# A change to a kernel

A Trainium2 kernel in raw Bass. Each change is traced through the code before it is run; then its result is given, and at the end why.

## The inputs

The reference program's inputs, by name, type and shape:

~~~text
L0_attn_x: float32 [2, 4096, 256]
L0_attn_time_mix_k: float32 [256]
L0_attn_time_mix_v: float32 [256]
L0_attn_time_mix_r: float32 [256]
L0_attn_W_k: float32 [256, 256]
L0_attn_W_v: float32 [256, 256]
L0_attn_W_r: float32 [256, 256]
L0_attn_W_o: float32 [256, 256]
L0_attn_time_decay: float32 [256]
L0_attn_time_first: float32 [256]
L0_ffn_w1_w: float32 [1024, 256]
L0_ffn_w1_s: float32 [1024]
L0_ffn_w2_w: float32 [1024, 256]
L0_ffn_w2_s: float32 [1024]
L0_ffn_h1_w: float32 [1024, 1024]
L0_ffn_h1_s: float32 [1024]
L0_ffn_h2_w: float32 [1024, 1024]
L0_ffn_h2_s: float32 [1024]
L0_ffn_w3_w: float32 [256, 1024]
L0_ffn_w3_s: float32 [256]
~~~

## The kernel

This version passes the check below.

~~~python
from contextlib import ExitStack
import numpy as np
import concourse.bass as bass
from concourse import mybir
F32 = mybir.dt.float32
F32R = mybir.dt.float32r
I32 = mybir.dt.int32
ALU = mybir.AluOpType
ACT = mybir.ActivationFunctionType
AX_X = mybir.AxisListType.X
P = 128
LN_EPS = 1e-5
WKV_EPS = 1e-9
CLAMP = 30.0
LOWEST = float(np.finfo(np.float32).min)
RSQRT_SEED = 0x5F3759DF
NEWTON_STEPS = 3
LOW_BITS = 0xFFF
def stand_alone(eng, spare):
    eng.sem_inc(spare, 1)
class Tally:
    def __init__(self, ctx, nc, name, per, unit=1):
        self.sem = ctx.enter_context(nc.semaphore(name))
        self.per, self.unit = per, unit
    def start(self, eng):
        eng.sem_inc(self.sem, self.per * self.unit)
    def wait(self, eng, tile, k=None):
        k = self.per if k is None else k
        eng.wait_ge(self.sem, tile * (self.per * self.unit) + (self.per + k) * self.unit)
    def add(self, instruction):
        instruction.then_inc(self.sem, self.unit)
        return instruction
class Chain:
    def __init__(self, ctx, nc, name, eng, per):
        self.sem = ctx.enter_context(nc.semaphore(name))
        self.eng, self.per, self.n = eng, per, 0
    def link(self, instruction):
        instruction.then_inc(self.sem, 1)
        self.n += 1
    def wait(self, tile):
        self.eng.wait_ge(self.sem, tile * self.per + self.n)
    def done(self, instruction, tile):
        self.link(instruction)
        self.wait(tile)
    def end_tile(self):
        assert self.n == self.per, (self.n, self.per)
        self.n = 0
def build(nc, x, vectors, w_mix, w_ffn, s3, out):
    n_seq, T, D = x.shape
    DC = D // P
    H = 1024
    HC = H // P
    TILE = 512
    SEG = TILE // n_seq
    HALVES = SEG // P
    NB = TILE // P
    NT = T // SEG
    SW = DC * TILE
    W12, HH, W3 = DC * H, HC * H, HC * D
    assert vectors.shape[1] == 5 * DC + 4 * HC and w_ffn.shape[1] == 2 * W12 + 2 * HH + W3
    x_tiles = x.rearrange("n (i h p) d -> n i p h d", h=HALVES, p=P)
    out_tiles = out.rearrange("n (i h p) d -> n i p h d", h=HALVES, p=P)
    with ExitStack() as ctx:
        def sb(name, shape, dt=F32):
            return ctx.enter_context(nc.sbuf_tensor(name, shape, dt))
        def overlay(name, shape, dt):
            with nc.sbuf_tensor(name, shape, dt) as t:
                return t
        def tally(name, per, unit=1):
            return Tally(ctx, nc, name, per, unit)
        NW = 2 * W12 + 2 * HH + W3
        w_raw = overlay("w_raw", [P, NW], F32)
        w_rnd = sb("w_rnd", [P, NW], F32R)
        wm = sb("wm", [P, 4, DC, D])
        x_in = sb("x_in", [P, NB, D])
        norm = sb("norm", [P, NB * D])
        seq = sb("seq", [P, DC, n_seq, SEG + 1])
        mix_k = sb("mix_k", [P, DC, TILE])
        mix_v = sb("mix_v", [P, DC, TILE])
        mix_r = sb("mix_r", [P, DC, TILE])
        x2_hi = overlay("x2_hi", [P, DC, TILE], F32R)
        k_sb = sb("k_sb", [P, DC, TILE])
        x2_lo = overlay("x2_lo", [P, DC, TILE], F32R)
        r_sb = sb("r_sb", [P, DC, TILE])
        v_sb = sb("v_sb", [P, DC, TILE])
        x1_next = sb("x1_next", [P, NB, D])
        x1 = sb("x1", [P, NB, D])
        check = overlay("check", [P, 2 * W12 // 2], I32)
        ha_hi = sb("ha_hi", [P, HC, TILE], F32R)
        ha_lo = sb("ha_lo", [P, HC, TILE], F32R)
        hb_hi = sb("hb_hi", [P, HC, TILE], F32R)
        hb_lo = sb("hb_lo", [P, HC, TILE], F32R)
        vec = sb("vec", [P, vectors.shape[1]])
        s3_row = sb("s3_row", [P, D])
        ident = sb("ident", [P, P])
        carry_x = sb("carry_x", [P, DC, n_seq, 1])
        carry_p = sb("carry_p", [P, DC, n_seq, 1])
        carry_q = sb("carry_q", [P, DC, n_seq, 1])
        stats = sb("stats", [P, NB, 6])
        moments = sb("moments", [P, NB, 2])
        var = sb("var", [P, NB])
        shifted = sb("shifted", [P, NB], I32)
        rstd = sb("rstd", [P, NB])
        newton = sb("newton", [P, 2, NB])
        inexact = sb("inexact", [P, 1])
        ones = sb("ones", [P, 1])
        general = sb("general", [1, 1], I32)
        F = [ctx.enter_context(nc.psum_tensor(f"ffn{i}", [P, 512], F32)) for i in range(4)]
        A = [ctx.enter_context(nc.psum_tensor(f"att{i}", [P, 512], F32)) for i in range(4)]
        PAIRS = [(F[2], F[3]), (F[0], F[1]), (A[0], A[1]), (A[2], A[3])]
        KVR_BANK = [A[2], A[3], A[0], A[1], A[2], A[3]]
        tmk, tmv, tmr, decay, first = (vec[:, DC * j:DC * (j + 1)] for j in range(5))
        s1, s2, sh1, sh2 = (vec[:, 5 * DC + HC * j:5 * DC + HC * (j + 1)] for j in range(4))
        norm_tok = norm[:].rearrange("p (b d) -> p b d", b=NB)
        norm_ch = norm[:].rearrange("p (c t) -> p c t", c=DC)
        out_tok = mix_v[:].rearrange("p c t -> p (c t)").rearrange("p (b d) -> p b d", b=NB)
        def by_seq(ap):
            return ap.rearrange("p c (n t) -> p c n t", n=n_seq)
        now, before = seq[:, :, :, 1:], seq[:, :, :, 0:SEG]
        def ffn_weights(w):
            a = 0
            parts = []
            for n, c in ((W12, DC), (W12, DC), (HH, HC), (HH, HC), (W3, HC)):
                parts.append(w[:, a:a + n].rearrange("p (c o) -> p c o", c=c))
                a += n
            return parts
        ld_const = ctx.enter_context(nc.semaphore("ld_const"))
        ld_w = ctx.enter_context(nc.semaphore("ld_w"))
        setup_pool = ctx.enter_context(nc.semaphore("setup_pool"))
        setup_dve = ctx.enter_context(nc.semaphore("setup_dve"))
        setup_ident = ctx.enter_context(nc.semaphore("setup_ident"))
        spare = ctx.enter_context(nc.semaphore("spare"))
        flag_sum = ctx.enter_context(nc.semaphore("flag_sum"))
        flag_set = ctx.enter_context(nc.semaphore("flag_set"))
        rounded = ctx.enter_context(nc.semaphore("rounded"))
        rounded_dve = ctx.enter_context(nc.semaphore("rounded_dve"))
        ld_x = tally("ld_x", n_seq, 16)
        st_out = tally("st_out", n_seq, 16)
        pe_xT, pe_kvr, pe_wo, pe_x2T = (tally(n, k) for n, k in (("pe_xT", DC), ("pe_kvr", 3 * DC), ("pe_wo", 2), ("pe_x2T", DC)))
        pe_ab, pe_h1, pe_h2, pe_w3 = (tally(n, k) for n, k in (("pe_ab", 2 * HC), ("pe_h1", HC), ("pe_h2", HC), ("pe_w3", 2)))
        act_x, act_kvr, act_exp, act_x2 = (tally(n, k) for n, k in (("act_x", 4), ("act_kvr", 3 * DC), ("act_exp", 5), ("act_x2", DC)))
        act_silu, act_hi, act_hi1, act_h1, act_hi2, act_h2 = (tally(n, HC) for n in ("act_silu", "act_hi", "act_hi1", "act_h1", "act_hi2", "act_h2"))
        dve_seed1, dve_seed2, dve_norm1, dve_norm2 = (tally(n, k) for n, k in (("dve_seed1", 1), ("dve_seed2", 1), ("dve_norm1", NB), ("dve_norm2", NB)))
        dve_mix, dve_pre, dve_q, dve_y, dve_x1, dve_x2 = (tally(n, k) for n, k in (
            ("dve_mix", 3 * DC), ("dve_pre", 4), ("dve_q", 1), ("dve_y", 1), ("dve_x1", 2), ("dve_x2", DC)))
        dve_prod, dve_lo, dve_lo1, dve_lo2, dve_fin = (tally(n, k) for n, k in (
            ("dve_prod", HC), ("dve_lo", HC), ("dve_lo1", HC), ("dve_lo2", HC), ("dve_fin", 2)))
        pool_rs1, pool_rs2, pool_num, pool_out, pool_x1 = (tally(n, k) for n, k in (
            ("pool_rs1", 1), ("pool_rs2", 1), ("pool_num", 1), ("pool_out", 2), ("pool_x1", 1)))
        block = ctx.enter_context(nc.Block())
        @block.sync
        def _(sp):
            for t in (ld_x, st_out):
                t.start(sp)
            def load_x(t):
                dve_x1.wait(sp, t - 1)
                for n in range(n_seq):
                    ld_x.add(sp.dma_start(x_in[:, HALVES * n:HALVES * (n + 1), :], x_tiles[n, t]))
            def store(i):
                for j in range(2):
                    pool_out.wait(sp, i, j + 1)
                    st_out.add(sp.dma_start(out_tiles[j, i], out_tok[:, HALVES * j:HALVES * (j + 1), :]))
            load_x(0)
            sp.dma_start(vec[:], vectors).then_inc(ld_const, 16)
            sp.dma_start(wm[:], w_mix).then_inc(ld_const, 16)
            sp.dma_start(s3_row[:], s3.broadcast_to([P, D])).then_inc(ld_const, 16)
            a = 0
            for n in (W12, W12, HH, HH, W3):
                sp.dma_start(w_raw[:, a:a + n], w_ffn[:, a:a + n]).then_inc(ld_w, 16)
                a += n
            with sp.Fori(0, NT - 1) as i:
                load_x(i + 1)
                store(i)
            store(NT - 1)
            st_out.wait(sp, NT - 1)
        @block.tensor
        def _(pe):
            for t in (pe_xT, pe_kvr, pe_wo, pe_x2T, pe_ab, pe_h1, pe_h2, pe_w3):
                t.start(pe)
            def transpose_x(t):
                dve_norm1.wait(pe, t)
                for c in range(DC):
                    for b in range(NB):
                        mm = pe.transpose(A[c][:, b * P:(b + 1) * P], norm_tok[:, b, c * P:(c + 1) * P], ident[:])
                    pe_xT.add(mm)
            def project(t):
                for j in range(3 * DC):
                    which, e = divmod(j, DC)
                    src = (mix_k, mix_v, mix_r)[which]
                    dve_mix.wait(pe, t, j // DC * DC + DC)
                    if j >= 4:
                        act_kvr.wait(pe, t, j - 3)
                    for c in range(DC):
                        mm = pe.matmul(KVR_BANK[j][:], wm[:, which, c, e * P:(e + 1) * P], src[:, c, :],
                                       start=(c == 0), stop=(c == DC - 1))
                    pe_kvr.add(mm)
            def project_out(t):
                dve_y.wait(pe, t)
                for b in range(NB):
                    for c in range(DC):
                        mm = pe.matmul(A[b // 2][:, (b % 2) * D:(b % 2 + 1) * D], v_sb[:, c, b * P:(b + 1) * P],
                                       wm[:, 3, c, :], start=(c == 0), stop=(c == DC - 1))
                    if b % 2:
                        pe_wo.add(mm)
            def transpose_x2(t):
                dve_norm2.wait(pe, t)
                for c in range(DC):
                    for b in range(NB):
                        mm = pe.transpose(A[2 + c][:, b * P:(b + 1) * P], norm_tok[:, b, c * P:(c + 1) * P], ident[:])
                    pe_x2T.add(mm)
            def mlp(exact):
                w1, w2, wh1, wh2, w3 = ffn_weights(w_rnd if exact else w_raw)
                def act(ap):
                    return ap if exact else ap.bitcast(F32)
                def gate(i):
                    dve_x2.wait(pe, i)
                    if exact:
                        pe.wait_ge(rounded, 2)
                    for m in range(HC):
                        if m == 1:
                            dve_fin.wait(pe, i - 1)
                        if m >= 4:
                            dve_lo.wait(pe, i, m - 3)
                        for w, bank in zip((w1, w2), PAIRS[m % 4]):
                            for c in range(DC):
                                pe.matmul(bank[:], w[:, c, m * P:(m + 1) * P], act(x2_hi[:, c, :]), start=(c == 0), stop=False)
                                mm = pe.matmul(bank[:], w[:, c, m * P:(m + 1) * P], act(x2_lo[:, c, :]), start=False, stop=(c == DC - 1))
                            pe_ab.add(mm)
                def hidden(i, w, hi, lo, ready, before_, evacuated, done, chunks):
                    for m in chunks:
                        if m < 4:
                            tally_, k = before_(m)
                            tally_.wait(pe, i, k)
                        else:
                            evacuated.wait(pe, i, m - 3)
                        for c in range(HC):
                            if m == 0 and c + 1 > before_(0)[1]:
                                ready.wait(pe, i, c + 1)
                            pe.matmul(F[m % 4][:], w[:, c, m * P:(m + 1) * P], act(hi[:, c, :]), start=(c == 0), stop=False)
                            mm = pe.matmul(F[m % 4][:], w[:, c, m * P:(m + 1) * P], act(lo[:, c, :]), start=False, stop=(c == HC - 1))
                        done.add(mm)
                def hidden1(i, chunks):
                    if exact and 0 in chunks:
                        pe.wait_ge(rounded_dve, 1)
                    hidden(i, wh1, ha_hi, ha_lo, dve_lo, lambda m: (dve_lo, 6), dve_lo1, pe_h1, chunks)
                def hidden2(i, chunks):
                    if exact and 0 in chunks:
                        pe.wait_ge(rounded_dve, 2)
                    hidden(i, wh2, hb_hi, hb_lo, dve_lo1, lambda m: (dve_lo1, m + 5), dve_lo2, pe_h2, chunks)
                def last(i):
                    if exact:
                        pe.wait_ge(rounded_dve, 3)
                    dve_lo2.wait(pe, i, 6)
                    for b in range(NB):
                        bank = F[b // 2][:, (b % 2) * D:(b % 2 + 1) * D]
                        for c in range(HC):
                            if b == 0 and c >= 6:
                                dve_lo2.wait(pe, i, c + 1)
                            pe.matmul(bank, act(ha_hi[:, c, b * P:(b + 1) * P]), w3[:, c, :], start=(c == 0), stop=False)
                            mm = pe.matmul(bank, act(ha_lo[:, c, b * P:(b + 1) * P]), w3[:, c, :], start=False, stop=(c == HC - 1))
                        if b % 2:
                            pe_w3.add(mm)
                with pe.Fori(0, NT - 1) as i:
                    gate(i)
                    hidden1(i, [0])
                    transpose_x(i + 1)
                    hidden1(i, [1, 2])
                    project(i + 1)
                    hidden1(i, range(3, HC))
                    hidden2(i, range(4))
                    project_out(i + 1)
                    hidden2(i, range(4, HC))
                    transpose_x2(i + 1)
                    last(i)
                i = NT - 1
                gate(i)
                hidden1(i, range(HC))
                hidden2(i, range(HC))
                last(i)
            pe.wait_ge(setup_pool, 1)
            transpose_x(0)
            pe.wait_ge(ld_const, 16 * 3)
            project(0)
            project_out(0)
            transpose_x2(0)
            pe.wait_ge(setup_dve, 3)
            pe.matmul(F[0][0:1, 0:1], inexact[:], ones[:], start=True, stop=True).then_inc(flag_sum, 1)
            pe.wait_ge(flag_set, 1)
            flag = pe.value_load(general[0:1, 0:1], min_val=0, max_val=LOW_BITS * P)
            with pe.If(flag > 0):
                mlp(exact=False)
            with pe.Else():
                mlp(exact=True)
        @block.scalar
        def _(act):
            for t in (act_x, act_kvr, act_exp, act_x2, act_silu, act_hi, act_hi1, act_h1, act_hi2, act_h2):
                t.start(act)
            def copy_x(t):
                pool_num.wait(act, t - 1)
                act_x.wait(act, t - 1)
                act_x.add(act.activation(seq[:, :, :, 0:1], carry_x[:], ACT.Copy))
                for c in range(DC):
                    pe_xT.wait(act, t, c + 1)
                    act_x.add(act.activation(now[:, c], A[c][:].rearrange("p (n t) -> p n t", n=n_seq), ACT.Copy))
                act_x.wait(act, t, 3)
                act_x.add(act.activation(carry_x[:], seq[:, :, :, SEG:SEG + 1], ACT.Copy))
            def copy_kvr(t):
                for j in range(3 * DC):
                    which, e = divmod(j, DC)
                    pe_kvr.wait(act, t, j + 1)
                    act_kvr.add(act.activation((k_sb, v_sb, r_sb)[which][:, e, :], KVR_BANK[j][:], ACT.Copy))
            def exps(t):
                for k, (ap, sign) in enumerate(((mix_r, -1.0), (norm_ch, 1.0), (mix_v, 1.0), (mix_k, -1.0))):
                    if k == 0:
                        dve_pre.wait(act, t)
                    act_exp.add(act.activation(ap[:], ap[:], ACT.Exp, scale=sign))
                act_kvr.wait(act, t)
                act_exp.add(act.activation(r_sb[:], r_sb[:], ACT.Exp, scale=-1.0))
            def round_x2(t):
                for c in range(DC):
                    pe_x2T.wait(act, t, c + 1)
                    act_x2.add(act.activation(x2_hi[:, c, :], A[2 + c][:], ACT.Copy))
            def gate(i):
                def silu(m):
                    pe_ab.wait(act, i, 2 * m + 1)
                    if m >= 2:
                        dve_prod.wait(act, i, m - 1)
                    act_silu.add(act.activation(mix_k[:, m % 2, :], PAIRS[m % 4][0][:], ACT.Silu, scale=s1[:, m:m + 1]))
                def hi(m):
                    dve_prod.wait(act, i, m + 1)
                    act_hi.add(act.activation(ha_hi[:, m, :], PAIRS[m % 4][1][:], ACT.Copy))
                for m in range(HC):
                    silu(m)
                    if m:
                        hi(m - 1)
                hi(HC - 1)
            def gelu(i, m, scale, ready, hi, hi_done, done):
                ready.wait(act, i, m + 1)
                hi_done.add(act.activation(hi[:, m, :], F[m % 4][:], ACT.Gelu, scale=scale[:, m:m + 1]))
                hi_done.wait(act, i, m + 1)
                done.add(act.activation(F[m % 4][:], F[m % 4][:], ACT.Gelu, scale=scale[:, m:m + 1]))
            def gelu1(i, m):
                gelu(i, m, sh1, pe_h1, hb_hi, act_hi1, act_h1)
            def gelu2(i, m):
                gelu(i, m, sh2, pe_h2, ha_hi, act_hi2, act_h2)
            act.wait_ge(setup_pool, 2)
            copy_x(0)
            copy_kvr(0)
            exps(0)
            round_x2(0)
            act.wait_ge(flag_set, 1)
            flag = act.value_load(general[0:1, 0:1], min_val=0, max_val=LOW_BITS * P)
            with act.If(flag == 0):
                for j in range(2):
                    act.activation(w_rnd[:, j * W12:(j + 1) * W12], w_raw[:, j * W12:(j + 1) * W12], ACT.Copy).then_inc(rounded, 1)
            with act.Fori(0, NT - 1) as i:
                gate(i)
                gelu1(i, 0)
                copy_x(i + 1)
                gelu1(i, 1)
                gelu1(i, 2)
                copy_kvr(i + 1)
                gelu1(i, 3)
                exps(i + 1)
                for m in range(4, HC):
                    gelu1(i, m)
                for m in range(HC):
                    gelu2(i, m)
                round_x2(i + 1)
            i = NT - 1
            gate(i)
            for m in range(HC):
                gelu1(i, m)
            for m in range(HC):
                gelu2(i, m)
        @block.vector
        def _(dve):
            chain = Chain(ctx, nc, "dve_chain", dve, 41)
            for t in (dve_seed1, dve_seed2, dve_norm1, dve_norm2, dve_mix, dve_pre, dve_q, dve_y, dve_x1, dve_x2,
                      dve_prod, dve_lo, dve_lo1, dve_lo2, dve_fin):
                t.start(dve)
            def statistics(t, src, seed):
                chain.wait(t)
                for b in range(NB):
                    chain.link(dve.bn_stats(stats[:, b, :], src[:, b, :]))
                chain.wait(t)
                stand_alone(dve, spare)
                for b in range(NB):
                    chain.link(dve.bn_aggr(moments[:, b, :], stats[:, b, :]))
                chain.wait(t)
                chain.done(dve.tensor_scalar(var[:], moments[:, :, 1], LN_EPS, None, ALU.add), t)
                chain.done(dve.tensor_scalar(shifted[:], var[:].bitcast(I32), 1, None, ALU.arith_shift_right), t)
                seed.add(dve.tensor_scalar(rstd[:].bitcast(I32), shifted[:], -1.0, float(RSQRT_SEED), ALU.mult, ALU.add))
            def normalise(t, src, refined, done):
                refined.wait(dve, t)
                for b in range(NB):
                    done.add(dve.tensor_scalar(norm_tok[:, b, :], src[:, b, :], moments[:, b, 0:1], rstd[:, b:b + 1],
                                               ALU.subtract, ALU.mult))
            def ln1_statistics(t):
                ld_x.wait(dve, t)
                statistics(t, x_in, dve_seed1)
            def ln1(t):
                normalise(t, x_in, pool_rs1, dve_norm1)
            def mix(t):
                act_x.wait(dve, t)
                st_out.wait(dve, t - 2)
                dve_prod.wait(dve, t - 1)
                chain.done(dve.tensor_tensor(by_seq(norm_ch), now, before, ALU.subtract), t)
                for dst, tm in ((mix_k, tmk), (mix_v, tmv), (mix_r, tmr)):
                    for c in range(DC):
                        dve_mix.add(dve.scalar_tensor_tensor(
                            by_seq(dst[:])[:, c], by_seq(norm_ch)[:, c], tm[:, c:c + 1], before[:, c], ALU.mult, ALU.add))
            def running_max(t):
                act_kvr.wait(dve, t, DC)
                dve_mix.wait(dve, t)
                chain.done(dve.tensor_copy(seq[:, :, :, 0:1], carry_p[:]), t)
                for c in range(DC):
                    for n in range(n_seq):
                        chain.link(dve.tensor_tensor_scan(
                            now[:, c, n, :], decay[:, c:c + 1].broadcast_to([P, SEG]), by_seq(k_sb[:])[:, c, n, :],
                            carry_p[:, c, n, :], ALU.add, ALU.max))
                chain.wait(t)
                chain.link(dve.tensor_copy(carry_p[:], seq[:, :, :, SEG:SEG + 1]))
            def exponents(t):
                k4 = by_seq(k_sb[:])
                pe_kvr.wait(dve, t, DC)
                for c in range(DC):
                    chain.link(dve.scalar_tensor_tensor(by_seq(mix_k[:])[:, c], k4[:, c], first[:, c:c + 1], before[:, c], ALU.add, ALU.subtract))
                for c in range(DC):
                    chain.link(dve.scalar_tensor_tensor(by_seq(norm_ch)[:, c], before[:, c], decay[:, c:c + 1], k4[:, c], ALU.add, ALU.subtract))
                chain.wait(t)
                pe_kvr.wait(dve, t, 2 * DC)
                dve_pre.add(dve.tensor_scalar(mix_v[:], mix_k[:], 0.0, -CLAMP, ALU.min, ALU.max))
                dve_pre.wait(dve, t, 1)
                dve_pre.add(dve.tensor_scalar(mix_k[:], mix_k[:], 0.0, CLAMP, ALU.max, ALU.min))
                pe_kvr.wait(dve, t, 3 * DC)
                dve_pre.add(dve.tensor_scalar(mix_r[:], norm_ch, 0.0, CLAMP, ALU.max, ALU.min))
                dve_pre.wait(dve, t, 3)
                dve_pre.add(dve.tensor_scalar(norm_ch, norm_ch, 0.0, -CLAMP, ALU.min, ALU.max))
            def recurrence(t):
                act_exp.wait(dve, t, 2)
                chain.done(dve.tensor_tensor(mix_r[:], mix_r[:], v_sb[:], ALU.mult), t)
                chain.link(dve.tensor_copy(seq[:, :, :, 0:1], carry_q[:]))
                for c in range(DC):
                    for n in range(n_seq):
                        chain.link(dve.tensor_tensor_scan(
                            now[:, c, n, :], by_seq(norm_ch)[:, c, n, :], by_seq(mix_r[:])[:, c, n, :],
                            carry_q[:, c, n, :], ALU.mult, ALU.add))
                chain.wait(t)
                dve_q.add(dve.tensor_copy(carry_q[:], seq[:, :, :, SEG:SEG + 1]))
            def denominator(t):
                act_exp.wait(dve, t)
                chain.done(dve.scalar_tensor_tensor(k_sb[:], mix_k[:], WKV_EPS, mix_v[:], ALU.add, ALU.add), t)
                chain.done(dve.scalar_tensor_tensor(r_sb[:], r_sb[:], 1.0, k_sb[:], ALU.add, ALU.mult), t)
            def invert(t, c):
                chain.link(dve.reciprocal(k_sb[:, c, :], r_sb[:, c, :]))
            def weigh(t):
                pool_num.wait(dve, t)
                chain.wait(t)
                dve_y.add(dve.tensor_tensor(v_sb[:], mix_r[:], k_sb[:], ALU.mult))
            def residual(t):
                pool_x1.wait(dve, t - 1)
                for j in range(2):
                    pe_wo.wait(dve, t, j + 1)
                    dve_x1.add(dve.tensor_tensor(x1_next[:, 2 * j:2 * j + 2, :], A[j][:].rearrange("p (b d) -> p b d", b=2),
                                                 x_in[:, 2 * j:2 * j + 2, :], ALU.add))
            def ln2_statistics(t):
                dve_x1.wait(dve, t)
                statistics(t, x1_next, dve_seed2)
            def ln2(t):
                normalise(t, x1_next, pool_rs2, dve_norm2)
            def rest_x2(t):
                for c in range(DC):
                    act_x2.wait(dve, t, c + 1)
                    dve_x2.add(dve.tensor_tensor(x2_lo[:, c, :], A[2 + c][:], x2_hi[:, c, :].bitcast(F32), ALU.subtract))
            def prod(i, m):
                act_silu.wait(dve, i, m + 1)
                pe_ab.wait(dve, i, 2 * m + 2)
                b = PAIRS[m % 4][1]
                dve_prod.add(dve.scalar_tensor_tensor(b[:], b[:], s2[:, m:m + 1], mix_k[:, m % 2, :], ALU.mult, ALU.mult))
            def lo(i, m):
                act_hi.wait(dve, i, m + 1)
                dve_lo.add(dve.tensor_tensor(ha_lo[:, m, :], PAIRS[m % 4][1][:], ha_hi[:, m, :].bitcast(F32), ALU.subtract))
            def lo1(i, m):
                act_h1.wait(dve, i, m + 1)
                dve_lo1.add(dve.tensor_tensor(hb_lo[:, m, :], F[m % 4][:], hb_hi[:, m, :].bitcast(F32), ALU.subtract))
            def lo2(i, m):
                act_h2.wait(dve, i, m + 1)
                dve_lo2.add(dve.tensor_tensor(ha_lo[:, m, :], F[m % 4][:], ha_hi[:, m, :].bitcast(F32), ALU.subtract))
            def finish(i):
                st_out.wait(dve, i - 1)
                for j in range(2):
                    pe_w3.wait(dve, i, j + 1)
                    dve_fin.add(dve.tensor_tensor(out_tok[:, 2 * j:2 * j + 2, :], F[j][:].rearrange("p (b d) -> p b d", b=2),
                                                  s3_row[:].rearrange("p (a d) -> p a d", a=1).broadcast_to([P, 2, D]), ALU.mult))
            dve.memset(ones[:], 1.0).then_inc(setup_dve, 1)
            ln1_statistics(0)
            ln1(0)
            dve.wait_ge(ld_const, 16 * 3)
            dve.wait_ge(setup_pool, 2)
            mix(0)
            running_max(0)
            exponents(0)
            recurrence(0)
            denominator(0)
            for c in range(DC):
                invert(0, c)
            weigh(0)
            residual(0)
            ln2_statistics(0)
            ln2(0)
            rest_x2(0)
            chain.end_tile()
            w_bits = w_raw[:].bitcast(I32)
            CHUNK = W12
            n_chunks = NW // CHUNK
            seen = ctx.enter_context(nc.semaphore("seen"))
            dve.wait_ge(ld_w, 16 * 5)
            dve.tensor_tensor(check[:], w_bits[:, 0:CHUNK], w_bits[:, CHUNK:2 * CHUNK], ALU.bitwise_or).then_inc(seen, 1)
            for j in range(2, n_chunks):
                dve.wait_ge(seen, j - 1)
                dve.tensor_tensor(check[:], check[:], w_bits[:, j * CHUNK:(j + 1) * CHUNK], ALU.bitwise_or).then_inc(seen, 1)
            dve.wait_ge(seen, n_chunks - 1)
            dve.tensor_scalar(check[:], check[:], LOW_BITS, None, ALU.bitwise_and).then_inc(seen, 1)
            dve.wait_ge(seen, n_chunks)
            dve.tensor_reduce(inexact[:], check[:], AX_X, ALU.max).then_inc(setup_dve, 2)
            dve.wait_ge(flag_sum, 1)
            dve.tensor_copy(general[:], F[0][0:1, 0:1]).then_inc(flag_set, 1)
            dve.wait_ge(flag_set, 1)
            flag = dve.value_load(general[0:1, 0:1], min_val=0, max_val=LOW_BITS * P)
            with dve.If(flag == 0):
                a = 2 * W12
                for n in (HH, HH, W3):
                    dve.tensor_copy(w_rnd[:, a:a + n], w_raw[:, a:a + n]).then_inc(rounded_dve, 1)
                    a += n
            def gate(i, t):
                prod(i, 0)
                for m in range(1, HC):
                    prod(i, m)
                    lo(i, m - 1)
                    if m == 2 and t is not None:
                        ln1_statistics(t)
                    if m == 5 and t is not None:
                        ln1(t)
                lo(i, HC - 1)
            with dve.Fori(0, NT - 1) as i:
                t = i + 1
                gate(i, t)
                lo1(i, 0)
                mix(t)
                lo1(i, 1)
                lo1(i, 2)
                running_max(t)
                exponents(t)
                lo1(i, 3)
                recurrence(t)
                denominator(t)
                invert(t, 0)
                for m in range(4, HC):
                    lo1(i, m)
                invert(t, 1)
                weigh(t)
                for m in range(4):
                    lo2(i, m)
                residual(t)
                ln2_statistics(t)
                lo2(i, 4)
                ln2(t)
                for m in range(5, HC):
                    lo2(i, m)
                rest_x2(t)
                finish(i)
                chain.end_tile()
            i = NT - 1
            gate(i, None)
            for m in range(HC):
                lo1(i, m)
            for m in range(HC):
                lo2(i, m)
            finish(i)
        @block.gpsimd
        def _(pool):
            for t in (pool_rs1, pool_rs2, pool_num, pool_out, pool_x1):
                t.start(pool)
            chain = Chain(ctx, nc, "pool_chain", pool, 2 * (4 * NEWTON_STEPS - 1) + 2)
            def refine(t, seed, done):
                seed.wait(pool, t)
                for step in range(NEWTON_STEPS):
                    chain.done(pool.tensor_tensor(newton[:, 0, :], rstd[:], rstd[:], ALU.mult), t)
                    chain.link(pool.tensor_tensor(newton[:, 1, :], newton[:, 0, :], var[:], ALU.mult))
                    chain.wait(t)
                    stand_alone(pool, spare)
                    chain.done(pool.tensor_scalar(newton[:, 0, :], newton[:, 1, :], -0.5, 1.5, ALU.mult, ALU.add), t)
                    y = pool.tensor_tensor(rstd[:], rstd[:], newton[:, 0, :], ALU.mult)
                    if step < NEWTON_STEPS - 1:
                        chain.done(y, t)
                    else:
                        done.add(y)
            def numerator(t):
                act_exp.wait(pool, t, 4)
                dve_q.wait(pool, t)
                chain.link(pool.tensor_tensor(v_sb[:], mix_v[:], v_sb[:], ALU.mult))
                chain.done(pool.tensor_tensor(by_seq(norm_ch), by_seq(mix_k[:]), before, ALU.mult), t)
                pool_num.add(pool.tensor_tensor(mix_r[:], v_sb[:], norm_ch, ALU.add))
            def add_x1(i):
                pool_x1.wait(pool, i)
                for j in range(2):
                    dve_fin.wait(pool, i, j + 1)
                    o = out_tok[:, 2 * j:2 * j + 2, :]
                    pool_out.add(pool.tensor_tensor(o, o, x1[:, 2 * j:2 * j + 2, :], ALU.add))
            def keep_x1(t):
                dve_x1.wait(pool, t)
                pool_out.wait(pool, t - 1)
                stand_alone(pool, spare)
                pool_x1.add(pool.tensor_copy(x1[:], x1_next[:]))
            pool.memset(ident[:], 0.0).then_inc(setup_ident, 1)
            pool.wait_ge(setup_ident, 1)
            pool.affine_select(out=ident[:], in_=ident[:], compare_op=ALU.not_equal, fill=1.0, base=0,
                               pattern=[[-1, P]], channel_multiplier=1).then_inc(setup_pool, 1)
            pool.memset(carry_x[:], 0.0)
            pool.memset(carry_q[:], 0.0)
            pool.memset(carry_p[:], LOWEST).then_inc(setup_pool, 1)
            refine(0, dve_seed1, pool_rs1)
            numerator(0)
            refine(0, dve_seed2, pool_rs2)
            keep_x1(0)
            chain.end_tile()
            with pool.Fori(0, NT - 1) as i:
                refine(i + 1, dve_seed1, pool_rs1)
                numerator(i + 1)
                refine(i + 1, dve_seed2, pool_rs2)
                add_x1(i)
                keep_x1(i + 1)
                chain.end_tile()
            add_x1(NT - 1)
_ORDER = ("x", "vectors", "w_mix", "w_ffn", "s3")
def kernel(**inputs):
    import concourse.bacc as bacc
    from concourse.bass_utils import run_bass_kernel_spmd
    a = {k.removeprefix("L0_"): np.asarray(v) for k, v in inputs.items()}
    def columns(v):
        return v.reshape(-1, P).T
    def by_input(w):
        return w.T.reshape(-1, P, w.shape[0]).transpose(1, 0, 2)
    arrays = {
        "x": a["attn_x"],
        "vectors": np.concatenate([columns(a[k]) for k in (
            "attn_time_mix_k", "attn_time_mix_v", "attn_time_mix_r", "attn_time_decay", "attn_time_first",
            "ffn_w1_s", "ffn_w2_s", "ffn_h1_s", "ffn_h2_s")], axis=1),
        "w_mix": np.stack([by_input(a[f"attn_W_{k}"]) for k in "kvro"], axis=1),
        "w_ffn": np.concatenate([by_input(a[f"ffn_{k}_w"]).reshape(P, -1) for k in ("w1", "w2", "h1", "h2", "w3")], axis=1),
        "s3": a["ffn_w3_s"].reshape(1, -1),
    }
    arrays = {f"in_{k}": np.ascontiguousarray(v) for k, v in arrays.items()}
    nc = bacc.Bacc("TRN2", target_bir_lowering=False, num_devices=1)
    args = [nc.dram_tensor(f"in_{k}", arrays[f"in_{k}"].shape, F32, kind="ExternalInput").ap() for k in _ORDER]
    args.append(nc.dram_tensor("out", a["attn_x"].shape, F32, kind="ExternalOutput").ap())
    build(nc, *args)
    r = run_bass_kernel_spmd(nc, [arrays], core_ids=[0])
    return r.results[0]["out"]
~~~

## The check

Each version is built for the chip and then run in the instruction-level simulator with its race detector on. The run must end, and the outputs must be finite and agree with the reference within bounds. A version can fail by a data race, a semaphore race, a deadlock, NaN or inf, wrong values, a read of memory that it has not written, or a refusal by the build. The simulator fills memory that was never written with NaN and refuses most reads of bytes that still belong to an earlier tile. The race detector takes semaphore waits and drains, with what follows from them, as order. Queue order serves between TensorE's matmuls and transposes, except in the row-tile case below; on another engine it does not order a compute instruction's write after an earlier compute instruction's read, whatever the distance. It also counts as data races, when nothing orders them, two engines on one PSUM bank and 32-partition quadrant, reads included; two matmuls from different row tiles of one tiling mode into one bank and quadrant; and two Pool instructions in which different Q7 cores both read or both write the same 16 partitions, the cores being counted from each operand's start partition. A wait on an engine's compute instruction covers its earlier compute instructions. Most reads of SBUF or PSUM bytes last written under another tensor's name are refused, padding included.

## Change 1, to the kernel above

~~~diff
--- before.py
+++ after.py
@@ -125,7 +125,7 @@
                 a += n
             return parts
         ld_const = ctx.enter_context(nc.semaphore("ld_const"))
-        ld_w = ctx.enter_context(nc.semaphore("ld_w"))
+        ld_w = [ctx.enter_context(nc.semaphore(f"ld_{k}")) for k in ("w1", "w2", "h1", "h2", "w3")]
         setup_pool = ctx.enter_context(nc.semaphore("setup_pool"))
         setup_dve = ctx.enter_context(nc.semaphore("setup_dve"))
         setup_ident = ctx.enter_context(nc.semaphore("setup_ident"))
@@ -137,7 +137,7 @@
         ld_x = tally("ld_x", n_seq, 16)
         st_out = tally("st_out", n_seq, 16)
         pe_xT, pe_kvr, pe_wo, pe_x2T = (tally(n, k) for n, k in (("pe_xT", DC), ("pe_kvr", 3 * DC), ("pe_wo", 2), ("pe_x2T", DC)))
-        pe_ab, pe_h1, pe_h2, pe_w3 = (tally(n, k) for n, k in (("pe_ab", 2 * HC), ("pe_h1", HC), ("pe_h2", HC), ("pe_w3", 2)))
+        pe_a, pe_b, pe_h1, pe_h2, pe_w3 = (tally(n, k) for n, k in (("pe_a", HC), ("pe_b", HC), ("pe_h1", HC), ("pe_h2", HC), ("pe_w3", 2)))
         act_x, act_kvr, act_exp, act_x2 = (tally(n, k) for n, k in (("act_x", 4), ("act_kvr", 3 * DC), ("act_exp", 5), ("act_x2", DC)))
         act_silu, act_hi, act_hi1, act_h1, act_hi2, act_h2 = (tally(n, HC) for n in ("act_silu", "act_hi", "act_hi1", "act_h1", "act_hi2", "act_h2"))
         dve_seed1, dve_seed2, dve_norm1, dve_norm2 = (tally(n, k) for n, k in (("dve_seed1", 1), ("dve_seed2", 1), ("dve_norm1", NB), ("dve_norm2", NB)))
@@ -165,8 +165,8 @@
             sp.dma_start(wm[:], w_mix).then_inc(ld_const, 16)
             sp.dma_start(s3_row[:], s3.broadcast_to([P, D])).then_inc(ld_const, 16)
             a = 0
-            for n in (W12, W12, HH, HH, W3):
-                sp.dma_start(w_raw[:, a:a + n], w_ffn[:, a:a + n]).then_inc(ld_w, 16)
+            for n, loaded in zip((W12, W12, HH, HH, W3), ld_w):
+                sp.dma_start(w_raw[:, a:a + n], w_ffn[:, a:a + n]).then_inc(loaded, 16)
                 a += n
             with sp.Fori(0, NT - 1) as i:
                 load_x(i + 1)
@@ -175,7 +175,7 @@
             st_out.wait(sp, NT - 1)
         @block.tensor
         def _(pe):
-            for t in (pe_xT, pe_kvr, pe_wo, pe_x2T, pe_ab, pe_h1, pe_h2, pe_w3):
+            for t in (pe_xT, pe_kvr, pe_wo, pe_x2T, pe_a, pe_b, pe_h1, pe_h2, pe_w3):
                 t.start(pe)
             def transpose_x(t):
                 dve_norm1.wait(pe, t)
@@ -216,17 +216,18 @@
                     dve_x2.wait(pe, i)
                     if exact:
                         pe.wait_ge(rounded, 2)
-                    for m in range(HC):
-                        if m == 1:
+                    order = [(m, j) for m in range(HC - 2) for j in range(2)] + [(m, j) for j in range(2) for m in (HC - 2, HC - 1)]
+                    for m, j in order:
+                        if m == 1 and j == 0:
                             dve_fin.wait(pe, i - 1)
-                        if m >= 4:
+                        if m >= 4 and j == 0:
                             dve_lo.wait(pe, i, m - 3)
-                        for w, bank in zip((w1, w2), PAIRS[m % 4]):
+                        for w, bank in (((w1, w2)[j], PAIRS[m % 4][j]),):
                             for c in range(DC):
                                 pe.matmul(bank[:], w[:, c, m * P:(m + 1) * P], act(x2_hi[:, c, :]), start=(c == 0), stop=False)
                                 mm = pe.matmul(bank[:], w[:, c, m * P:(m + 1) * P], act(x2_lo[:, c, :]), start=False, stop=(c == DC - 1))
-                            pe_ab.add(mm)
-                def hidden(i, w, hi, lo, ready, before_, evacuated, done, chunks):
+                            (pe_a if w is w1 else pe_b).add(mm)
+                def hidden(i, w, hi, lo, hi_ready, ready, before_, evacuated, done, chunks):
                     for m in chunks:
                         if m < 4:
                             tally_, k = before_(m)
@@ -234,19 +235,22 @@
                         else:
                             evacuated.wait(pe, i, m - 3)
                         for c in range(HC):
-                            if m == 0 and c + 1 > before_(0)[1]:
+                            new = m == 0 and c + 1 > before_(0)[1]
+                            if new:
+                                hi_ready.wait(pe, i, c + 1)
+                            pe.matmul(F[m % 4][:], w[:, c, m * P:(m + 1) * P], act(hi[:, c, :]), start=(c == 0), stop=False)
+                            if new:
                                 ready.wait(pe, i, c + 1)
-                            pe.matmul(F[m % 4][:], w[:, c, m * P:(m + 1) * P], act(hi[:, c, :]), start=(c == 0), stop=False)
                             mm = pe.matmul(F[m % 4][:], w[:, c, m * P:(m + 1) * P], act(lo[:, c, :]), start=False, stop=(c == HC - 1))
                         done.add(mm)
                 def hidden1(i, chunks):
                     if exact and 0 in chunks:
                         pe.wait_ge(rounded_dve, 1)
-                    hidden(i, wh1, ha_hi, ha_lo, dve_lo, lambda m: (dve_lo, 6), dve_lo1, pe_h1, chunks)
+                    hidden(i, wh1, ha_hi, ha_lo, act_hi, dve_lo, lambda m: (dve_lo, 6), dve_lo1, pe_h1, chunks)
                 def hidden2(i, chunks):
                     if exact and 0 in chunks:
                         pe.wait_ge(rounded_dve, 2)
-                    hidden(i, wh2, hb_hi, hb_lo, dve_lo1, lambda m: (dve_lo1, m + 5), dve_lo2, pe_h2, chunks)
+                    hidden(i, wh2, hb_hi, hb_lo, act_hi1, dve_lo1, lambda m: (dve_lo1, m + 5), dve_lo2, pe_h2, chunks)
                 def last(i):
                     if exact:
                         pe.wait_ge(rounded_dve, 3)
@@ -262,14 +266,14 @@
                             pe_w3.add(mm)
                 with pe.Fori(0, NT - 1) as i:
                     gate(i)
-                    hidden1(i, [0])
+                    hidden1(i, [0, 1])
                     transpose_x(i + 1)
-                    hidden1(i, [1, 2])
+                    hidden1(i, [2, 3])
                     project(i + 1)
-                    hidden1(i, range(3, HC))
-                    hidden2(i, range(4))
+                    hidden1(i, range(4, HC))
+                    hidden2(i, range(5))
                     project_out(i + 1)
-                    hidden2(i, range(4, HC))
+                    hidden2(i, range(5, HC))
                     transpose_x2(i + 1)
                     last(i)
                 i = NT - 1
@@ -322,17 +326,17 @@
                     act_x2.add(act.activation(x2_hi[:, c, :], A[2 + c][:], ACT.Copy))
             def gate(i):
                 def silu(m):
-                    pe_ab.wait(act, i, 2 * m + 1)
+                    pe_a.wait(act, i, m + 1)
                     if m >= 2:
                         dve_prod.wait(act, i, m - 1)
                     act_silu.add(act.activation(mix_k[:, m % 2, :], PAIRS[m % 4][0][:], ACT.Silu, scale=s1[:, m:m + 1]))
                 def hi(m):
                     dve_prod.wait(act, i, m + 1)
                     act_hi.add(act.activation(ha_hi[:, m, :], PAIRS[m % 4][1][:], ACT.Copy))
-                for m in range(HC):
+                silu(0)
+                for m in range(1, HC):
                     silu(m)
-                    if m:
-                        hi(m - 1)
+                    hi(m - 1)
                 hi(HC - 1)
             def gelu(i, m, scale, ready, hi, hi_done, done):
                 ready.wait(act, i, m + 1)
@@ -356,13 +360,15 @@
             with act.Fori(0, NT - 1) as i:
                 gate(i)
                 gelu1(i, 0)
+                gelu1(i, 1)
                 copy_x(i + 1)
-                gelu1(i, 1)
                 gelu1(i, 2)
+                gelu1(i, 3)
                 copy_kvr(i + 1)
-                gelu1(i, 3)
+                gelu1(i, 4)
+                gelu1(i, 5)
                 exps(i + 1)
-                for m in range(4, HC):
+                for m in range(6, HC):
                     gelu1(i, m)
                 for m in range(HC):
                     gelu2(i, m)
@@ -475,7 +481,7 @@
                     dve_x2.add(dve.tensor_tensor(x2_lo[:, c, :], A[2 + c][:], x2_hi[:, c, :].bitcast(F32), ALU.subtract))
             def prod(i, m):
                 act_silu.wait(dve, i, m + 1)
-                pe_ab.wait(dve, i, 2 * m + 2)
+                pe_b.wait(dve, i, m + 1)
                 b = PAIRS[m % 4][1]
                 dve_prod.add(dve.scalar_tensor_tensor(b[:], b[:], s2[:, m:m + 1], mix_k[:, m % 2, :], ALU.mult, ALU.mult))
             def lo(i, m):
@@ -493,33 +499,43 @@
                     pe_w3.wait(dve, i, j + 1)
                     dve_fin.add(dve.tensor_tensor(out_tok[:, 2 * j:2 * j + 2, :], F[j][:].rearrange("p (b d) -> p b d", b=2),
                                                   s3_row[:].rearrange("p (a d) -> p a d", a=1).broadcast_to([P, 2, D]), ALU.mult))
+            w_bits = w_raw[:].bitcast(I32)
+            CHUNK = W12
+            n_chunks = NW // CHUNK
+            chunk_of = [k for k, n in enumerate((W12, W12, HH, HH, W3)) for _ in range(n // CHUNK)]
+            seen = ctx.enter_context(nc.semaphore("seen"))
+            def gather_bits(chunks):
+                for j in chunks:
+                    for k in {chunk_of[j - 1], chunk_of[j]}:
+                        dve.wait_ge(ld_w[k], 16)
+                    so_far = w_bits[:, 0:CHUNK] if j == 1 else check[:]
+                    if j > 1:
+                        dve.wait_ge(seen, j - 1)
+                    dve.tensor_tensor(check[:], so_far, w_bits[:, j * CHUNK:(j + 1) * CHUNK], ALU.bitwise_or).then_inc(seen, 1)
             dve.memset(ones[:], 1.0).then_inc(setup_dve, 1)
             ln1_statistics(0)
             ln1(0)
             dve.wait_ge(ld_const, 16 * 3)
             dve.wait_ge(setup_pool, 2)
             mix(0)
+            gather_bits([1])
             running_max(0)
             exponents(0)
+            gather_bits([2, 3])
             recurrence(0)
             denominator(0)
             for c in range(DC):
                 invert(0, c)
             weigh(0)
+            gather_bits([4, 5])
             residual(0)
             ln2_statistics(0)
+            gather_bits([6])
             ln2(0)
+            gather_bits([7, 8, 9])
             rest_x2(0)
+            gather_bits([10])
             chain.end_tile()
-            w_bits = w_raw[:].bitcast(I32)
-            CHUNK = W12
-            n_chunks = NW // CHUNK
-            seen = ctx.enter_context(nc.semaphore("seen"))
-            dve.wait_ge(ld_w, 16 * 5)
-            dve.tensor_tensor(check[:], w_bits[:, 0:CHUNK], w_bits[:, CHUNK:2 * CHUNK], ALU.bitwise_or).then_inc(seen, 1)
-            for j in range(2, n_chunks):
-                dve.wait_ge(seen, j - 1)
-                dve.tensor_tensor(check[:], check[:], w_bits[:, j * CHUNK:(j + 1) * CHUNK], ALU.bitwise_or).then_inc(seen, 1)
             dve.wait_ge(seen, n_chunks - 1)
             dve.tensor_scalar(check[:], check[:], LOW_BITS, None, ALU.bitwise_and).then_inc(seen, 1)
             dve.wait_ge(seen, n_chunks)
@@ -533,46 +549,46 @@
                 for n in (HH, HH, W3):
                     dve.tensor_copy(w_rnd[:, a:a + n], w_raw[:, a:a + n]).then_inc(rounded_dve, 1)
                     a += n
-            def gate(i, t):
+            def gate(i):
                 prod(i, 0)
                 for m in range(1, HC):
                     prod(i, m)
                     lo(i, m - 1)
-                    if m == 2 and t is not None:
-                        ln1_statistics(t)
-                    if m == 5 and t is not None:
-                        ln1(t)
                 lo(i, HC - 1)
             with dve.Fori(0, NT - 1) as i:
                 t = i + 1
-                gate(i, t)
+                gate(i)
+                ln1_statistics(t)
                 lo1(i, 0)
+                ln1(t)
+                lo1(i, 1)
                 mix(t)
-                lo1(i, 1)
                 lo1(i, 2)
+                lo1(i, 3)
                 running_max(t)
                 exponents(t)
-                lo1(i, 3)
+                lo1(i, 4)
+                lo1(i, 5)
                 recurrence(t)
                 denominator(t)
                 invert(t, 0)
-                for m in range(4, HC):
+                for m in range(6, HC):
                     lo1(i, m)
                 invert(t, 1)
                 weigh(t)
-                for m in range(4):
+                for m in range(5):
                     lo2(i, m)
                 residual(t)
                 ln2_statistics(t)
-                lo2(i, 4)
+                lo2(i, 5)
                 ln2(t)
-                for m in range(5, HC):
+                for m in range(6, HC):
                     lo2(i, m)
                 rest_x2(t)
                 finish(i)
                 chain.end_tile()
             i = NT - 1
-            gate(i, None)
+            gate(i)
             for m in range(HC):
                 lo1(i, m)
             for m in range(HC):
~~~

### Trace

1. The hunks in order:
   - `ld_w` becomes five semaphores, one per weight DMA.
   - `pe_ab` splits into `pe_a` and `pe_b`, HC each. The SP loop increments its own `loaded`.
   - The PE `gate` walks an `order` list. `hidden` takes `hi_ready` and splits the wait for late chunks.
   - The PE loop regroups chunks: hidden1 [0,1], [2,3], 4..7; hidden2 0..4, 5..7.
   - ACT `silu` waits `pe_a`; its gate loop is respelled, and its gelu1 calls move.
   - DVE `prod` waits `pe_b`; `gather_bits` spreads the OR over the prelude, touching `check`, `w_raw`, `seen`.
   - The DVE loop moves ln1, lo1 and lo2.

2. Sizes. `A[b // 2][:, (b % 2) * D...]` fills 512 columns with D=256, so DC=2 and HC=8. W12=2048, HH=8192, W3=2048, NW=22528, `n_chunks`=11. `chunk_of` is [0,1,2,2,2,2,3,3,3,3,4], 11 entries.

3. Do the scattered calls cover the weights? The lists are [1], [2,3], [4,5], [6], [7,8,9], [10]: every j from 1 to 10. Trip j=1 waits ld_w[0] and ld_w[1], reads chunks 0 and 1 and sets `seen` to 1. Trip j=2 waits ld_w[1], ld_w[2] and `seen`≥1. Trip j=6 waits ld_w[2] and ld_w[3]. Trip j=10 waits ld_w[3], ld_w[4] and `seen`≥9, then makes it 10. The later `dve.wait_ge(seen, n_chunks - 1)` wants 10, so the mask and the reduce follow. Each DMA semaphore gets one increment of 16 and is waited at 16, which the Trainium skill (DMA: Bandwidth & Descriptors) gives as the full count meaning that all data landed.

4. Does `check` collide with live prelude data, now that it is written early? It is an overlay allocated after `x1` and given back, so `ha_hi` begins there: check is 8 KiB, `ha_hi` 16 KiB. `ha_hi` is first written by `hi(0)` in ACT's gate, after `act.wait_ge(flag_set, 1)`, and that follows the reduce of check. The j=1 trip takes `so_far` from `w_bits`, so check is not read before it is written. In the exact path w_rnd overwrites w_raw only after `flag_set`. This place is ordered.

5. Are the PE's weights still loaded before use? PE waits `flag_set`, incremented by DVE's `tensor_copy(general...)` after the DVE passed all five ld_w waits. Closed.

6. Gate order: (0,0),(0,1),…,(5,0),(5,1),(6,0),(7,0),(6,1),(7,1). `pe_a` increments for m=0..7 ascending, `pe_b` likewise; `w is w1` names the same object from the unpacked list. `silu(m)` waits `pe_a` m+1 and `prod(m)` waits `pe_b` m+1, each the group that filled its bank.

7. Bank reuse in the gate. Pair m=6 is (A0,A1), last used by m=2. (6,0) waits dve_lo 3, that is lo(2), which follows hi(2), prod(2) and silu(2); both A0 and A1 are free, so (6,1) needs no new wait. (7,0) waits dve_lo 4 for A2, A3. (1,0) waits dve_fin for F0, F1, and (1,1) comes after it.

8. Can (7,0) stall because (6,1) stands behind it? lo(3) on DVE is preceded by prod(4), which needs silu(4) and pe_b 5. hi(3) on ACT is preceded by silu(4), which needs pe_a 5 and prod(2). Both (4,0) and (4,1) are issued before (7,0). prod(6), needing pe_b 7, comes later than lo(4). No cycle.

9. `hidden`, m=0. hidden1 waits dve_lo 6, which covers chunks 0..5 and F0..F3 (last used by m=4, 5). At c=6, `act_hi` 7 guards ha_hi[6] and then `dve_lo` 7 guards ha_lo[6]; c=7 repeats with 8. hidden2 waits dve_lo1 5; at c=5..7, act_hi1 6..8 guards hb_hi and dve_lo1 6..8 guards hb_lo. `hi_done.add` is on the first Gelu, the writer of hb_hi. Later chunks follow these waits on the PE.

10. Does transpose_x(i+1) still find A0, A1 free? hidden1 m=0 has waited dve_lo 8, so lo(7) and all gate readers have ended. Norm is free too: rest_x2(i) on DVE waited act_x2, following pe_x2T, the last PE read of norm.

11. ln1 moved: `statistics` rewrites `moments` and `rstd`, read by ln2(i) on the same DVE, where queue order does not serve. ln2(i) increments dve_norm2, transpose_x2(i) waits it, round_x2 waits pe_x2T and rest_x2(i) waits act_x2 before the next ln1_statistics. Ordered. In the other direction, ln1's reads reach DVE back through dve_norm1, pe_xT and act_x in `mix`. The chain calls keep their relative order and number, so 41 links per tile still hold; gather_bits adds none.

12. Loop progress to project.
    - PE does hidden1 0 and 1; ACT does gelu1 0 and 1.
    - DVE does ln1_statistics, lo1(0), ln1, lo1(1). ln1 needs Pool's refine, first in Pool's iteration.
    - PE transposes, ACT copy_x runs, DVE mix runs.
    - PE hidden1 2, 3 needs only dve_lo 6; ACT gelu1 2, 3 and DVE lo1 2, 3 follow.
    - project waits dve_mix; its A0 use at j=2 follows act_x through mix. No cycle.

13. Middle of the loop. hidden1 m=4..7 wait dve_lo1 1..4, all before running_max on DVE. ACT does copy_kvr, gelu1 4, 5, then exps; DVE does running_max, exponents, lo1 4, 5, then recurrence. exps needs dve_pre from exponents, already ahead of lo1(4). gelu1 6, 7 follow exps; lo1 6, 7 follow denominator and invert(0). hidden2 m=0 at c=6 waits for gelu1(6), whose PE work precedes hidden2. It closes.

14. hidden2 now has m=4 before project_out. It waits dve_lo2 1. lo2(0) on DVE comes after weigh, and weigh needs pool_num and no later PE work. gelu2(0) needs pe_h2 1, already issued. DVE's lo2(4) needs hidden2 m=4, now ahead of project_out, so residual's pe_wo wait comes after it on both engines. lo2(5) follows ln2_statistics and needs PE m=5, right after project_out. `last` waits dve_lo2 6, 7, 8; F0 and F1 are freed by lo2 4 and 5. Ordered.

15. Overlays in the loop: x2_hi and x2_lo share k_sb and r_sb. copy_kvr(i+1) writes those after pe_kvr, behind gate(i) on the PE. weigh's read of k_sb precedes dve_y, project_out and round_x2. mix_k scratch: mix waits dve_prod of tile i, now wholly earlier on DVE.

16. Last tile: gate, then 8 hidden1, 8 hidden2, last. `gate(i)` lost its parameter at both call sites. hidden1 [0,1] and hidden2 range(5) contain 0, so the exact path keeps its `rounded_dve` waits.

17. No fault has been found. The riskiest new access is the late-chunk read of ha_hi/hb_hi, closed by `hi_ready.wait(pe, i, c + 1)`; next is the (6,1) write into A1, closed by dve_lo 3 before (6,0). Forecast: the version passes.

Verdict before the run: it passes the check (chance of passing: 90 in 100).

### Result

The version passed the check.

## Why change 1 passed

A near version failed with a semaphore race:

~~~text
SemaphoreRace: DVE (I-2479) waits for semaphore $101 ld_w >= 32, which can be met by SP (I-60) (incremented it to 16), SP (I-61) (incremented it to 32) and also by SP (I-63) (incremented it to 64), SP (I-64) (incremented it to 80): on hardware the wait may pass after either.
~~~

From that version to this one:

~~~diff
--- before.py
+++ after.py
@@ -126,5 +126,5 @@
             return parts
         ld_const = ctx.enter_context(nc.semaphore("ld_const"))
-        ld_w = ctx.enter_context(nc.semaphore("ld_w"))
+        ld_w = [ctx.enter_context(nc.semaphore(f"ld_{k}")) for k in ("w1", "w2", "h1", "h2", "w3")]
         setup_pool = ctx.enter_context(nc.semaphore("setup_pool"))
         setup_dve = ctx.enter_context(nc.semaphore("setup_dve"))
@@ -166,6 +166,6 @@
             sp.dma_start(s3_row[:], s3.broadcast_to([P, D])).then_inc(ld_const, 16)
             a = 0
-            for n in (W12, W12, HH, HH, W3):
-                sp.dma_start(w_raw[:, a:a + n], w_ffn[:, a:a + n]).then_inc(ld_w, 16)
+            for n, loaded in zip((W12, W12, HH, HH, W3), ld_w):
+                sp.dma_start(w_raw[:, a:a + n], w_ffn[:, a:a + n]).then_inc(loaded, 16)
                 a += n
             with sp.Fori(0, NT - 1) as i:
@@ -503,9 +503,10 @@
             CHUNK = W12
             n_chunks = NW // CHUNK
+            chunk_of = [k for k, n in enumerate((W12, W12, HH, HH, W3)) for _ in range(n // CHUNK)]
             seen = ctx.enter_context(nc.semaphore("seen"))
             def gather_bits(chunks):
                 for j in chunks:
-                    loaded = 1 + next(k for k, end in enumerate(np.cumsum((W12, W12, HH, HH, W3))) if (j + 1) * CHUNK <= end)
-                    dve.wait_ge(ld_w, 16 * loaded)
+                    for k in {chunk_of[j - 1], chunk_of[j]}:
+                        dve.wait_ge(ld_w[k], 16)
                     so_far = w_bits[:, 0:CHUNK] if j == 1 else check[:]
                     if j > 1:
~~~

The risk lay in checking weight chunks before all five weight DMAs had landed. In the near version the five loads shared one `ld_w`, and `gather_bits` waited on a partial count. For j=1, `loaded` is 2, so the wait is `ld_w >= 32`. The message says SP I-60 and I-61 can meet it, and also I-63 and I-64, whose loads are not among the first two. A count of 32 therefore does not show that w1 and w2 have landed.

The base kernel shared the semaphore too, but its only wait, `dve.wait_ge(ld_w, 16 * 5)`, asks for the sum of all five increments, so no subset can meet it.

The passing version gives each load its own semaphore: `.then_inc(loaded, 16)`, then `dve.wait_ge(ld_w[k], 16)` for both `chunk_of[j - 1]` and `chunk_of[j]`. Only one DMA can meet each wait. For j=1 these are w1 and w2; for j=10, h2 and w3.

The deciding rule is in the message, and the Trainium skill's DMA page agrees: with DMAs in flight on one semaphore, increments from a later one can fill the count of an earlier one. On a chip the near version could test bits not yet loaded (not run).

The trace in hindsight. The forecast was right. Step 3 decided it: one increment of 16 per semaphore, waited at 16, with every j from 1 to 10 covered. Recounted: NW is 22528, `n_chunks` 11, the last `seen` from the OR trips 10, and the chain still 41 links per tile. Step 3 rested on the full-count rule without naming the shared-semaphore hazard that the near version met. Step 17 ranked the `ha_hi`/`hb_hi` reads as riskiest, while the near run shows the weight waits were the fragile place. The pass settles, for the simulator, the doubts on bank reuse in steps 7 and 9 and on deadlock in steps 8 and 12 to 14.

To carry over. When one wait for the total of several DMAs is split into earlier partial waits, check that each partial count can be met only by the DMAs it is meant to cover, for instance by one semaphore per DMA in flight.
